# A change to a kernel

A Trainium2 kernel in raw Bass. Each change is traced through the code before it is run; then its result is given, and at the end why.

## The inputs

From the reference program:

~~~python
kernel_name = 'mk_hybrid_d1_jaxref_r8_99d317'
~~~

The reference program's inputs, by name, type and shape:

~~~text
L0_attn_a_x: float32 [16, 512, 128]
L0_attn_a_qkv_w: float32 [128, 384]
L0_attn_a_qkv_b: float32 [384]
L0_attn_a_out_w: float32 [128, 128]
L0_attn_a_out_b: float32 [128]
L0_attn_b_W_in: float32 [512, 128]
L0_attn_b_W_x: float32 [40, 256]
L0_attn_b_W_dt: float32 [256, 8]
L0_attn_b_b_dt: float32 [256]
L0_attn_b_A_log: float32 [256, 16]
L0_attn_b_W_bc: float32 [32, 256]
L0_attn_b_W_zy: float32 [256, 256]
L0_attn_b_W_mix: float32 [256, 256]
L0_attn_b_D: float32 [256]
L0_attn_b_ln_gamma: float32 [256]
L0_attn_b_ln_beta: float32 [256]
L0_attn_b_W_out: float32 [128, 256]
L0_ffn_router_w: float32 [8, 128]
L0_ffn_gate_w: float32 [8, 128, 256]
L0_ffn_gate_b: float32 [8, 256]
L0_ffn_up_w: float32 [8, 128, 256]
L0_ffn_up_b: float32 [8, 256]
L0_ffn_down_w: float32 [8, 256, 128]
L0_ffn_down_b: float32 [8, 128]
~~~

## The kernel

This version passes the check below. Parts that the changes do not touch are left out, as marked.

~~~python
from contextlib import ExitStack
import numpy as np
import concourse.bass as bass
from concourse import mybir
P = 128
F32 = mybir.dt.float32
BF16 = mybir.dt.bfloat16
U32 = mybir.dt.uint32
ALU = mybir.AluOpType
ACT = mybir.ActivationFunctionType
AX = mybir.AxisListType.X
B, T, DM = 16, 512, 128
TB = T // P
NH, HD = 16, 8
HG = 4
SCALE = HD ** -0.5
PARTS = 3
SLOTS = PARTS * PARTS
QR = SLOTS * HD
BIAS = 96
K_SLOTS = ((5, 7), (1, 8), (2, 4))
QUAD = 4
NE, DF = 8, 256
FB = DF // P
DI, NS, DR = 256, 16, 8
DB = DI // P
GC = 32
NK = P // GC
NCB = DI // GC
NM = NS // NK
NG = NM * NCB
NP = NG // 2
QP = NP // NM
PROD = 8
ITERS, STEP, EPS = 8, 0.99, 1e-5
TH = T // 2
HB = TH // P
RING = (0, 1, 2, 4)
NHID = 4
PE_Z, PE_X, PE_V, PE_BC, PE_U, PE_C = 3, 5, 7, 8, 10, 15
DVE_VAR, DVE_NORM, DVE_Y, DVE_BC, DVE_BCN, DVE_DU = 3, 4, 6, 8, 9, 10
POOL_SKIP = 15
AHEAD = 2
MAX_AT = 3
PE_START, ACT_START = (1, 2, 3), (4, 7)
DVE_START = ((1,), (2,), (3,), (4, 5), (6,), (7,), (8,), (9,))
FIRST = (tuple((m, j) for j in range(2) for m in range(NM))
         + tuple((m, j) for m in (2, 0, 1, 3) for j in range(2, QP)))
FIRST_BANK = (0, 1, 2) * 4 + RING
FIRST_PROD = (0, 1, 2, 4, 3, 6, 7, 5, 2, 3, 0, 1, 7, 0, 6, 7)
FIRST_SUMS = (0, 2, 4, 1, 3)
FIRST_SUM_AT = (8, 9, 10, 15)
FIRST_REP_AT = (3, 4, 7, 8)
REP_BANK = (5, 6, 7, 4)
BATCH = 2
NB = NP // BATCH
LAG = 3
SUM_AT = (6, 7, 7, 11, 13)
LATE_AT = (1, 2, 3)
class Place:
    def __init__(self, seq, section, turn=0):
        self.seq, self.section, self.turn = seq, section, turn
class Signal:
    def __init__(self, sem, before, turn, behind, unit=1):
        self.sem, self.n, self.unit = sem, (before, turn, behind), unit
        self.seen = [0, 0, 0]
        self.total = before + ITERS * turn + behind
    def up(self, at):
        self.seen[at.section] += 1
        return self.unit
    def count(self, at, k):
        before, turn, _ = self.n
        skipped = (0, before, before + ITERS * turn)[at.section]
        value = at.seq * (self.total * self.unit) + (skipped + k) * self.unit
        return value + at.turn * (turn * self.unit) if at.section == 1 else value
    def last(self, at):
        return self.count(at, self.seen[at.section])
def hybrid_kernel(nc, t, out):
    with ExitStack() as ctx:
        sems = []
        def sb(name, shape, dt=F32):
            return ctx.enter_context(nc.sbuf_tensor(name, shape, dt))
        def signal(name, before=0, turn=0, behind=0, unit=1):
            s = Signal(ctx.enter_context(nc.semaphore(name)), before, turn, behind, unit)
            sems.append((name, s))
            return s
        ps = ctx.enter_context(nc.psum_tensor("ps", [P, 8, 512], F32))
        WEIGHTS = {
# ... lines 89 to 125 left out
        def piece(n):
            at, used[0] = used[0], used[0] + n
            assert used[0] <= NG * T
            return region[:, at:at + n]
# ... lines 130 to 142 left out
        def ring(at, n):
            return work[:, at * T:(at + n) * T].rearrange("p (k t) -> p k t", t=T)
        slots = piece(2 * TB * NH * QR // 2).bitcast(BF16).rearrange(
            "p (k b h s c) -> p k b h s c", k=2, b=TB, h=NH, s=SLOTS)
        heads_flat = piece(QUAD * 2 * T // 2)
        heads = heads_flat.bitcast(BF16).rearrange("p (h k t) -> p h k t", h=QUAD, k=2)
        left = piece(2 * TB * DM)
        xnT_next = piece(T)
# ... lines 151 to 159 left out
        rsum = sb("rsum", [P, TB, HG])
        attn = work[:, 6 * T:7 * T].rearrange("p (b c) -> p b c", b=TB)
        attnT = work[:, 7 * T:8 * T]
        rt = sb("rt", [P, 8, TB, NE])
        top = sb("top", [P, TB, 8])
        topi = sb("topi", [P, TB, 8], U32)
        topf = sb("topf", [P, TB, 8])
        rs = sb("rs", [P, 4, TB])
        xn = work[:, 7 * T:8 * T].rearrange("p (b c) -> p b c", b=TB)
        gs = ring(0, 2)
        hid = ring(2, 4).rearrange("p (e f) t -> p e f t", f=FB)
        acc = work[:, 6 * T:7 * T].rearrange("p (b c) -> p b c", b=TB)
        yT = sb("yT", [P, DB, T + 1])
        x_mixed = sb("x_mixed", [P, TB, DI])
        skip_u = sb("skip_u", [P, 2, HB, DI])
        u_sb = sb("u_sb", [P, HB, DI])
        x_bc = sb("x_bc", [P, TB, 2 * NS])
        cT = sb("cT", [NE, T])[:]
        delta = sb("delta", [P, TB, DI])
        sp = [scr[:, 1024 * k:1024 * (k + 1)] for k in range(4)]
        bcq = sb("bcq", [P, TB, 2, NS])
        bcn = sb("bcn", [P, 2, HB, 2, NS])
        ss = sb("ss", [P, TB * 2])
        nrm = sb("nrm", [P, TB * 2])
        rn = sb("rn", [P, TB * 2])
        du = sb("du", [P, 2, HB, DI])
        crep = sb("crep", [P, 2, NM, TH])
        hst = work[:, 0:NHID * T].rearrange("p (k t) -> p k t", t=T)
        prod = work[:, NHID * T:].rearrange("p (k t) -> p k t", t=T)
        yscT = sb("yscT", [P, DB, TH])
        vn = yscT[:].rearrange("p h t -> p (h t)").rearrange("p (b d) -> p b d", b=HB)
        ytmp = sb("ytmp", [P, DB, TH])
        gz = ring(0, 2)
        gy = ring(2, 2)
        loaded = ctx.enter_context(nc.semaphore("loaded"))
        prepared = ctx.enter_context(nc.semaphore("prepared"))
        folded = ctx.enter_context(nc.semaphore("folded"))
        fold_kept = ctx.enter_context(nc.semaphore("fold_kept"))
        prep_a = ctx.enter_context(nc.semaphore("prep_a"))
        prepared_v = ctx.enter_context(nc.semaphore("prepared_v"))
        x_loaded = signal("x_loaded", 1, unit=16)
        x_free = signal("x_free", 1)
        experts_loaded = ctx.enter_context(nc.semaphore("experts_loaded"))
        out_ready = signal("out_ready", behind=1)
        stored = signal("stored", behind=1, unit=16)
        vchain = signal("vchain", 44, 8, 20)
        class Norm:
            def __init__(self, name, *n):
                self.var = signal(name + "_var", *n)
                self.std = signal(name + "_std", *n)
                self.xn = signal(name + "_xn", *(TB * k for k in n))
                self.turned = signal(name + "_turned", *n)
                self.xnT = signal(name + "_xnT", *n)
        nchain = signal("nchain", 7)
        n_att, n_moe, n_ssm = Norm("na", 1), Norm("nm", 1, 0, 1), Norm("ns", 1)
        qkv_done = signal("qkv_done", 2)
        qkv_taken = signal("qkv_taken", 2)
        rot_done = signal("rot_done", 1)
        heads_zero = signal("heads_zero", 1)
        part_done = signal("part_done", PARTS)
        repeated_a = signal("repeated_a", PARTS)
        repeated_v = signal("repeated_v", 1)
        qk_turned = signal("qk_turned", NH)
        qk_copied = signal("qk_copied", NH)
        v_zero = signal("v_zero", 1)
        v_ready = signal("v_ready", 1)
        scored = signal("scored", NH * TB)
        maxed = signal("maxed", NH * TB)
        max_parts = signal("max_parts", NH)
        max_turned = signal("max_turned", NH)
        max_copied = signal("max_copied", NH)
        rescored = signal("rescored", NH * TB)
        exped = signal("exped", NH * TB)
        weighed = signal("weighed", NH)
        o_copied = signal("o_copied", NH // HG)
        o_turned = signal("o_turned", NH // HG)
        o_normed = signal("o_normed", NH // HG)
        a_turned = signal("a_turned", 1)
        a_copied = signal("a_copied", 1)
        projected = signal("projected", 1)
        x1_ready = signal("x1_ready", 1)
        routed = signal("routed", 1, 0, 1)
        r_shift = signal("r_shift", 1, 0, 1)
        r_exp = signal("r_exp", 1, 0, 1)
        r_comb = signal("r_comb", 1, 0, 1)
        c_turned = signal("c_turned", 1, 0, 1)
        comb_copied = signal("comb_copied", 1, 0, 1)
        biased = signal("biased", 1, 0, 1)
        nf = NE * FB
        gated = signal("gated", nf, 0, nf)
        upped = signal("upped", nf, 0, nf)
        silued = signal("silued", nf, 0, nf)
        hidden = signal("hidden", nf, 0, nf)
        downed = signal("downed", NE, 0, NE)
        summed = signal("summed", NE, 0, NE)
        dl_done = signal("dl_done", 1)
        xmix_done = signal("xmix_done", 1)
        x_mixed_a = signal("x_mixed_a", 1)
        dl_abs = signal("dl_abs", 1)
        dl_relu = signal("dl_relu", 1)
        dl_exp = signal("dl_exp", 1)
        dl_slope = signal("dl_slope", 1)
        dl_ln = signal("dl_ln", 1)
        dl_ready = signal("dl_ready", 1)
        dl_rep = signal("dl_rep", NCB)
        da_ready = signal("da_ready", NP)
        da_cut = signal("da_cut", NB)
        y_ready = signal("y_ready", 1, 2, 2)
        front, once, looped = (2, 2, 0), (1, 2, 0), (0, 2, 0)
        bc_done = signal("bc_done", *once)
        ss_done = signal("ss_done", *once)
        nrm_done = signal("nrm_done", *once)
        bc_normed = signal("bc_normed", *once)
        u_done = signal("u_done", *looped)
        du_done = signal("du_done", *once)
        sq_done = signal("sq_done", *once)
        u_copied = signal("u_copied", *looped)
        skip_done = signal("skip_done", *front)
        c_rep = signal("c_rep", *front)
        c_copied = signal("c_copied", *front)
        filled = signal("filled", NM, 2 * NM, NM - 1)
        filled_a = signal("filled_a", 1)
        scan = (1, 2, 1)
        b_done = signal("b_done", *(NP * n for n in scan))
        scanned = signal("scanned", *(NP * n for n in scan))
        ended = [signal(f"ended{k}", NP // NHID, NP // NHID, unit=16) for k in range(NHID)]
        prod_done = signal("prod_done", *(NP * n for n in scan))
# ... lines 287 to 301 left out
        bank = lambda n: ps[:, n, :]
        blocks = lambda n: ps[:, n, :].rearrange("p (b c) -> p b c", b=TB)
        wide = ps[:, 5:7, :].rearrange("p k c -> p (k c)").rearrange("p (b c) -> p b c", b=TB)
        turned = ps[0:QR, 5, :].bitcast(BF16).rearrange("p (k t) -> p k t", k=2)
        qk_slots = slots.rearrange("p k b h s c -> p k (b h) s c")
        half5 = ps[:, 5, :].rearrange("p (b c) -> p b c", b=HB)
# ... lines 308 to 310 left out
        def begin_with(start, steps):
            seen = [list(s.seen) for _, s in sems]
            for step in range(steps):
                start(Place(0, 0), step)
            for (_, s), before in zip(sems, seen):
                s.seen[:] = before
# ... lines 317 to 326 left out
            eng.dma_start(down_b[:], t["down_b"]).then_inc(stored.sem, 16)
            for dst, name in ((gate_w, "gate_w"), (up_w, "up_w"), (down_w, "down_w")):
                eng.dma_start(dst[:], t[name]).then_inc(experts_loaded, 16)
            def keep_ends(at, ks, slots):
                for p, (m, j) in enumerate(slots):
                    g = NCB * m + 2 * j
                    eng.wait_ge(scanned.sem, scanned.count(at, NP * ks + p + 1))
                    eng.dma_start(
                        hend[:, g:g + 2],
                        hst[:, p % NHID, :].rearrange("p (s t) -> p s t", s=2)[:, :, TH - 1],
                        allow_slow_non_contiguous=True).then_inc(ended[p % NHID].sem, ended[p % NHID].up(at))
            def loop_ends(b):
                keep_ends(Place(b, 0), 0, FIRST)
                with eng.Fori(0, ITERS) as i:
                    keep_ends(Place(b, 1, i), 1, [divmod(p, QP) for p in range(NP)])
            with eng.Fori(0, B - 1) as b:
                loop_ends(b)
                eng.wait_ge(x_free.sem, b + 1)
                eng.dma_start(x_in[:], x_t[b + 1]).then_inc(x_loaded.sem, 16)
                eng.wait_ge(out_ready.sem, b + 1)
                eng.dma_start(out_t[b], x_out).then_inc(stored.sem, 16)
            begun = [list(e.seen) for e in ended]
            for e in ended:
                e.seen[:] = (0, 0, 0)
            loop_ends(B - 1)
            assert begun == [list(e.seen) for e in ended]
            eng.wait_ge(x_free.sem, B)
            eng.dma_start(x_in[:], x_t[B - 1]).then_inc(x_loaded.sem, 16)
            eng.wait_ge(out_ready.sem, B)
            eng.dma_start(out_t[B - 1], x_out).then_inc(stored.sem, 16)
            eng.wait_ge(stored.sem, 16 * (B + 1))
            eng.wait_ge(experts_loaded, 16 * 3)
            x_loaded.seen[0] = x_free.n[0]
            stored.seen[2] = 1
        @block.tensor
        def _(eng):
            def keep_busy(n, to):
                for _ in range(n):
                    eng.transpose(ps[:, to, 0:P], ident[:], ident[:])
            def turn_norm(at, n, dst):
                for tb in range(TB):
                    eng.wait_ge(n.xn.sem, n.xn.count(at, tb + 1))
                    mm = eng.transpose(dst[:, tb, :], xn[:, tb, :], ident[:])
                mm.then_inc(n.turned.sem, n.turned.up(at))
            def start(at, step):
                if step == 0:
                    turn_norm(at, n_att, blocks(5))
                if step in (1, 2):
                    if step == 1:
                        eng.wait_ge(n_att.xnT.sem, n_att.xnT.count(at, 1))
                    else:
                        eng.wait_ge(qkv_taken.sem, qkv_taken.count(at, 1))
                    for k in range(2):
                        tb = 2 * (step - 1) + k
                        mm = eng.matmul(ps[:, 4 + k, 0:3 * DM], xnT_next[:, tb * P:(tb + 1) * P],
                                        w["qkv_w"][:], start=True, stop=True)
                    mm.then_inc(qkv_done.sem, qkv_done.up(at))
            def attention(at):
                def turn_head(h):
                    if h == 0:
                        eng.wait_ge(repeated_a.sem, repeated_a.count(at, PARTS))
                        eng.wait_ge(repeated_v.sem, repeated_v.count(at, 1))
                    else:
                        eng.wait_ge(qk_copied.sem, qk_copied.count(at, h))
                    for k in range(2):
                        for tb in range(TB):
                            mm = eng.transpose(
                                turned[:, k, tb * P:(tb + 1) * P],
                                slots[:, k, tb, h].rearrange("p s c -> p (s c)"), ident_b[:])
                    mm.then_inc(qk_turned.sem, qk_turned.up(at))
                def score(h, qb):
                    u = TB * h + qb
                    if qb == 0:
                        eng.wait_ge(qk_copied.sem, qk_copied.count(at, h + 1))
                    if u >= 3:
                        eng.wait_ge(maxed.sem, maxed.count(at, u - 2))
                    q, k = heads[0:BIAS, h % QUAD, 0], heads[0:BIAS, h % QUAD, 1]
                    mm = eng.matmul(bank(u % 3), q[:, qb * P:(qb + 1) * P], k,
                                    start=True, stop=True)
                    mm.then_inc(scored.sem, scored.up(at))
                def turn_max(h):
                    eng.wait_ge(max_parts.sem, max_parts.count(at, h + 1))
                    if h > 0:
                        eng.wait_ge(max_copied.sem, max_copied.count(at, h))
                    for tb in range(TB):
                        mm = eng.matmul(ps[BIAS:BIAS + 2, 6, tb * P:(tb + 1) * P],
                                        smax_b[:, h % 2, tb, :], ident_b[:],
                                        start=(tb == 0), stop=(tb == TB - 1))
                    mm.then_inc(max_turned.sem, max_turned.up(at))
                def rescore(h, kb):
                    u = TB * h + kb
                    if kb == 0:
                        eng.wait_ge(max_copied.sem, max_copied.count(at, h + 1))
                    if u >= 2:
                        eng.wait_ge(exped.sem, exped.count(at, u - 1))
                    q, k = heads[0:BIAS + 2, h % QUAD, 0], heads[0:BIAS + 2, h % QUAD, 1]
                    mm = eng.matmul(bank(3 + u % 2), k[:, kb * P:(kb + 1) * P], q,
                                    start=True, stop=True)
                    mm.then_inc(rescored.sem, rescored.up(at))
                def weigh(c, kb):
                    eng.wait_ge(exped.sem, exped.count(at, TB * (HG * c + HG - 1) + kb + 1))
                    if c == 0 and kb == 0:
                        eng.wait_ge(v_ready.sem, v_ready.count(at, 1))
                    if c > 0 and kb == 0:
                        eng.wait_ge(o_normed.sem, o_normed.count(at, c))
                    for j in range(HG):
                        mm = eng.matmul(ps[32 * j:32 * j + 32, 7, :],
                                        vaug[:, kb, HG * c + j, :], probsT[:, j, kb, :],
                                        start=(kb == 0), stop=(kb == TB - 1))
                    mm.then_inc(weighed.sem, weighed.up(at))
                def turn_out(c):
                    eng.wait_ge(o_copied.sem, o_copied.count(at, c + 1))
                    for tb in range(TB):
                        mm = eng.transpose(blocks(7)[:, tb, :], oT[:, tb * P:(tb + 1) * P], ident[:])
                    mm.then_inc(o_turned.sem, o_turned.up(at))
                keep_busy(9, 0)
                turn_head(0)
                keep_busy(12, 0)
                turn_head(1)
                for h in range(NH + AHEAD + 2):
                    behind = h - AHEAD
                    for b in range(TB):
                        if h < NH:
                            score(h, b)
                        if b == MAX_AT - 1 and 1 <= h <= NH:
                            turn_max(h - 1)
                        if behind >= HG and behind % HG == 0:
                            weigh(behind // HG - 1, b)
                        if 0 <= behind < NH:
                            rescore(behind, b)
                    if h + 2 < NH:
                        turn_head(h + 2)
                    if behind > HG and behind % HG == 1:
                        turn_out(behind // HG - 1)
                eng.wait_ge(o_normed.sem, o_normed.count(at, NH // HG))
                for tb in range(TB):
                    mm = eng.transpose(blocks(7)[:, tb, :], attn[:, tb, :], ident[:])
# ... lines 464 to 551 left out
            def repeat_delta(at, cb):
                for tb in range(TB):
                    for k in range(NK):
                        mm = eng.matmul(
                            blocks(REP_BANK[cb % 4])[GC * k:GC * (k + 1), tb, :],
                            delta[:, tb, GC * cb:GC * (cb + 1)], ident[:],
                            start=(tb == 0), stop=(tb == TB - 1))
                mm.then_inc(dl_rep.sem, dl_rep.up(at))
# ... lines 560 to 591 left out
            def tokens(hf, tb, shift=1):
                at = (hf * HB + tb) * P + shift
                return slice(at, at + P)
            def front_x(at, hf, kf):
                eng.wait_ge(c_copied.sem, c_copied.count(at, kf))
                for tb in range(HB):
                    eng.matmul(ps[:, 7, tb * 32:(tb + 1) * 32], ident[:], x_bc[:, hf * HB + tb, :],
                               start=(tb == 0), stop=False)
                for tb in range(HB):
                    eng.matmul(half6[:, tb, :], ident[:], x_mixed[:, hf * HB + tb, :],
                               start=(tb == 0), stop=False)
# ... lines 603 to 610 left out
            def front_u(at, hf, kf):
                for tb in range(HB):
                    for h in range(DB):
                        mm = eng.matmul(half6[:, tb, :], yT[:, h, tokens(hf, tb)], mix_y[:, h, :],
                                        start=False, stop=(tb == HB - 1 and h == DB - 1))
                mm.then_inc(u_done.sem, u_done.up(at))
            def front_c(at, hf, kf):
                if at.section == 1:
                    eng.wait_ge(bc_normed.sem, bc_normed.count(at, kf + 1))
                    eng.wait_ge(du_done.sem, du_done.count(at, kf + 1))
                    eng.wait_ge(u_copied.sem, u_copied.count(at, kf + 1))
                repeat_c(at, hf, 6)
# ... lines 623 to 633 left out
            def back_d(at, hf, kb):
                eng.wait_ge(skip_done.sem, skip_done.count(at, kb - 1))
                for tb in range(HB):
                    eng.matmul(half5[:, tb, :], ident[:], skip_u[:, hf, tb, :],
                               start=(tb == 0), stop=False)
# ... lines 639 to 646 left out
            def back_v(at, hf, kb):
                eng.wait_ge(v_done.sem, v_done.count(at, kb + 1))
                for h in range(DB):
                    for tb in range(HB):
                        mm = eng.transpose(ps[:, 5, h * TH + tb * P:h * TH + (tb + 1) * P],
                                           vn[:, tb, h * P:(h + 1) * P], ident[:])
                mm.then_inc(vt_done.sem, vt_done.up(at))
# ... lines 654 to 704 left out
            def gate_y(hf, e):
                for h in range(DB):
                    mm = eng.matmul(ps[:, 6 + e, hf * TH:(hf + 1) * TH],
                                    w["w_zy"][:, h, e * P:(e + 1) * P],
                                    yT[:, h, hf * TH:(hf + 1) * TH],
                                    start=False, stop=(hf == 1 and h == DB - 1))
                return mm
            def gate_x():
                for e in range(DB):
                    eng.matmul(bank(6 + e), w["w_in_z"][:, e * P:(e + 1) * P], xnT[:],
                               start=True, stop=False)
# ... lines 716 to 726 left out
            eng.wait_ge(stored.sem, 16)
            eng.wait_ge(loaded, 16 * n_loads)
            eng.wait_ge(prepared, 1)
            for h in range(DB):
                eng.matmul(ps[:, 0, 0:DI], early["w_in_c"][:, h, :], early["w_mix"][:, h, :],
                           start=(h == 0), stop=(h == DB - 1))
            for h in range(DB):
                eng.matmul(ps[:, 1, 0:2 * NS], early["w_in_c"][:, h, :], early["w_x"][:, h, DR:DR + 2 * NS],
                           start=(h == 0), stop=(h == DB - 1))
            for h in range(DB):
                mm = eng.matmul(ps[0:DR, 2, 0:P], early["w_x"][:, h, 0:DR], early["w_in_c"][:, h, :],
                                start=(h == 0), stop=(h == DB - 1))
            mm.then_inc(folded, 1)
            eng.wait_ge(fold_kept, 1)
            eng.matmul(ps[:, 3, 0:DI], low_in, early["w_dt"], start=True, stop=True).then_inc(folded, 1)
            eng.wait_ge(fold_kept, 2)
            begin_with(start, len(PE_START))
            with eng.Fori(0, B) as b:
                at = Place(b, 0)
                attention(at)
                mixture(at)
                ssm_inputs(at)
                with eng.Fori(0, ITERS) as i:
                    turn = Place(b, 1, i)
                    scan_unit(turn, 1, 0, 0, 0)
                    scan_unit(turn, 0, 1, 1, 1)
                at = Place(b, 2)
                scan_unit(at, 1, 0, 0, None)
                back_d(at, 1, 1)
                back_z(at, 1, 1)
                keep_busy(16, 1)
                back_v(at, 1, 1)
                keep_busy(4, 1)
                ssm_output(at)
                mixture(at, Place(b + 1, 0))
        @block.scalar
        def _(eng):
            def root(at, n):
                eng.wait_ge(n.var.sem, n.var.count(at, 1))
                eng.activation(std[:], meanvar[:, :, 1], ACT.Sqrt, bias=eps[:]
                    ).then_inc(n.std.sem, n.std.up(at))
            def copy_turned(at, n, dst, src):
                eng.wait_ge(n.turned.sem, n.turned.count(at, 1))
                eng.activation(dst, src, ACT.Copy).then_inc(n.xnT.sem, n.xnT.up(at))
            def start(at, step):
                if step == 0:
                    root(at, n_att)
                if step == 1:
                    copy_turned(at, n_att, xnT_next, bank(5))
                if step >= 2:
                    part = step - 2
                    eng.wait_ge(part_done.sem, part_done.count(at, part + 1))
                    s = PARTS * part
                    eng.activation(qk_slots[:, 0, :, s + 1:s + 3, :],
                                   qk_slots[:, 0, :, s:s + 1, :].broadcast_to([P, TB * NH, 2, HD]),
                                   ACT.Copy).then_inc(repeated_a.sem, repeated_a.up(at))
            def attention(at):
                def copy_head(h):
                    eng.wait_ge(qk_turned.sem, qk_turned.count(at, h + 1))
                    if h == 0:
                        eng.wait_ge(heads_zero.sem, heads_zero.count(at, 1))
                    if h >= QUAD:
                        eng.wait_ge(rescored.sem, rescored.count(at, TB * (h - QUAD + 1)))
                    eng.activation(heads[0:QR, h % QUAD], turned, ACT.Copy
                                   ).then_inc(qk_copied.sem, qk_copied.up(at))
                def copy_max(h):
                    eng.wait_ge(max_turned.sem, max_turned.count(at, h + 1))
                    eng.activation(heads[BIAS:BIAS + 2, h % QUAD, 0], ps[BIAS:BIAS + 2, 6, :],
                                   ACT.Copy).then_inc(max_copied.sem, max_copied.up(at))
                def exp(h, kb):
                    eng.wait_ge(rescored.sem, rescored.count(at, TB * h + kb + 1))
                    if h >= HG and h % HG == 0:
                        eng.wait_ge(weighed.sem, weighed.count(at, h - HG + kb + 1))
                    eng.activation(probsT[:, h % HG, kb, :], bank(3 + (TB * h + kb) % 2), ACT.Exp,
                                   scale=SCALE).then_inc(exped.sem, exped.up(at))
                def copy_out(c):
                    eng.wait_ge(weighed.sem, weighed.count(at, TB * (c + 1)))
                    eng.activation(oT, bank(7), ACT.Copy).then_inc(o_copied.sem, o_copied.up(at))
                copy_head(0)
                copy_head(1)
                for h in range(NH + AHEAD + 2):
                    behind = h - AHEAD
                    for b in range(TB):
                        if b == MAX_AT and 1 <= h <= NH and h % 2 == 0:
                            copy_max(h - 1)
                        if 0 <= behind < NH:
                            exp(behind, b)
                    if behind >= HG and behind % HG == 0:
                        copy_out(behind // HG - 1)
                    if h + 2 < NH:
                        copy_head(h + 2)
                eng.wait_ge(a_turned.sem, a_turned.count(at, 1))
                eng.activation(attnT, bank(7), ACT.Copy).then_inc(a_copied.sem, a_copied.up(at))
            def mixture(at, coming=None):
                root(at, n_moe)
                copy_turned(at, n_moe, xnT[:], bank(4))
                eng.wait_ge(r_shift.sem, r_shift.count(at, 1))
                eng.activation(rt[:, 1], rt[:, 0], ACT.Exp).then_inc(r_exp.sem, r_exp.up(at))
                def silu(u):
                    e, f = divmod(u, FB)
                    eng.wait_ge(gated.sem, gated.count(at, u + 1))
                    if u >= 2:
                        eng.wait_ge(hidden.sem, hidden.count(at, u - 1))
                    eng.activation(gs[:, u % 2, :], bank(u % 2), ACT.Silu,
                                                 bias=w["gate_b"][:, e, f:f + 1]
                                                     ).then_inc(silued.sem, silued.up(at))
                for u in range(4):
                    silu(u)
                eng.wait_ge(c_turned.sem, c_turned.count(at, 1))
                eng.activation(cT, ps[0:NE, 5, :], ACT.Copy
                    ).then_inc(comb_copied.sem, comb_copied.up(at))
                for u in range(4, NE * FB):
                    silu(u)
                    if coming is not None and u in ACT_START:
                        start(coming, ACT_START.index(u))
                if coming is not None:
                    for step in range(len(ACT_START), 2 + PARTS):
                        start(coming, step)
            def ssm_inputs(at):
                root(at, n_ssm)
                eng.activation(exp_one[:], one[:], ACT.Exp)
                copy_turned(at, n_ssm, xnT[:], bank(4))
                eng.wait_ge(dl_done.sem, dl_done.count(at, 1))
                eng.activation(sp[1], ps[:, 5:7, :].rearrange("p h t -> p (h t)"), ACT.Abs
                               ).then_inc(dl_abs.sem, dl_abs.up(at))
                eng.wait_ge(dl_abs.sem, dl_abs.count(at, 1))
                eng.activation(sp[1], sp[1], ACT.Exp, scale=-1.0).then_inc(dl_exp.sem, dl_exp.up(at))
                eng.wait_ge(dl_exp.sem, dl_exp.count(at, 1))
                eng.activation(delta[:].rearrange("p b c -> p (b c)"), sp[1], ACT.Identity, bias=one[:], scale=-0.5
                               ).then_inc(dl_slope.sem, dl_slope.up(at))
                eng.activation(sp[3], sp[1], ACT.Ln, bias=one[:]).then_inc(dl_ln.sem, dl_ln.up(at))
                eng.wait_ge(bc_done.sem, bc_done.count(at, 1))
                eng.activation(bcq[:].rearrange("p b k n -> p (b k n)"), ps[:, 7, 0:TB * 2 * NS],
                               ACT.Square).then_inc(sq_done.sem, sq_done.up(at))
                eng.wait_ge(xmix_done.sem, xmix_done.count(at, 1))
                eng.activation(x_mixed[:].rearrange("p b c -> p (b c)"),
                               ps[:, 0:2, :].rearrange("p k c -> p (k c)"), ACT.Copy
                               ).then_inc(x_mixed_a.sem, x_mixed_a.up(at))
                eng.activation(x_bc[:].rearrange("p b c -> p (b c)"), ps[:, 7, 0:P], ACT.Copy)
                eng.wait_ge(ss_done.sem, ss_done.count(at, 1))
                eng.activation(nrm[:], ss[:], ACT.Sqrt).then_inc(nrm_done.sem, nrm_done.up(at))
                eng.activation(exp_one[:], one[:], ACT.Exp)
                eng.wait_ge(du_done.sem, du_done.count(at, 1))
                eng.wait_ge(bc_normed.sem, bc_normed.count(at, 1))
                fill(at, 0, NM - 1, 0)
                fill(at, 0, NM - 1, 1).then_inc(filled_a.sem, filled_a.up(at))
                eng.wait_ge(c_rep.sem, c_rep.count(at, 1))
                eng.activation(crep[:, 0].rearrange("p m t -> p (m t)"),
                               ps[:, 2:4, :].rearrange("p k c -> p (k c)"), ACT.Copy
                               ).then_inc(c_copied.sem, c_copied.up(at))
                for p, (m, j) in enumerate(FIRST):
                    for cb in (2 * j, 2 * j + 1):
                        eng.wait_ge(dl_rep.sem, dl_rep.count(at, cb + 1))
# ... lines 880 to 884 left out
            def front_square(at, hf, kf):
                eng.wait_ge(bc_done.sem, bc_done.count(at, kf + 1))
                eng.activation(bcq[:, 0:HB].rearrange("p b k n -> p (b k n)"), ps[:, 7, 0:HB * 2 * NS],
                               ACT.Square).then_inc(sq_done.sem, sq_done.up(at))
            def front_keep(at, hf, kf):
                eng.wait_ge(du_done.sem, du_done.count(at, kf + 1))
                eng.activation(u_sb[:], half6, ACT.Copy).then_inc(u_copied.sem, u_copied.up(at))
            def front_root(at, hf, kf):
                eng.wait_ge(ss_done.sem, ss_done.count(at, kf + 1))
                eng.activation(nrm[:, 0:HB * 2], ss[:, 0:HB * 2], ACT.Sqrt).then_inc(nrm_done.sem, nrm_done.up(at))
            def front_c(at, hf, kf):
                eng.wait_ge(c_rep.sem, c_rep.count(at, kf + 1))
                eng.activation(crep[:, hf].rearrange("p m t -> p (m t)"),
                               ps[:, 6:8, :].rearrange("p k c -> p (k c)"), ACT.Copy
                               ).then_inc(c_copied.sem, c_copied.up(at))
            def fill(at, hf, m, tb):
                for k in range(NK):
                    n = NK * m + k
                    ins = eng.activation(
                        scan_in[:, m, tb, :, k, :], du[:, hf, tb, :].rearrange("p (e c) -> p e c", c=GC),
                        ACT.Copy, scale=bcn[:, hf, tb, 0, n:n + 1])
                return ins
            def front_fill(at, hf, ks, kf):
                eng.wait_ge(du_done.sem, du_done.count(at, kf + 1))
                eng.wait_ge(bc_normed.sem, bc_normed.count(at, kf + 1))
                eng.wait_ge(b_done.sem, b_done.count(at, NP * ks + QP))
                fill(at, hf, 0, 0)
                fill(at, hf, 0, 1).then_inc(filled.sem, filled.up(at))
                front_c(at, hf, kf)
            def back_sum(at, hf, kb):
                eng.wait_ge(nsummed.sem, nsummed.count(at, LAG + NB * kb))
                eng.activation(yscT[:].rearrange("p h t -> p (h t)"), bank(3),
                                                 ACT.Copy).then_inc(ysc_copied.sem, ysc_copied.up(at))
            def back_keep(at, hf, kb):
                for h in range(DB):
                    ins = eng.activation(ytmp[:, h, :], yT[:, h, hf * TH + 1:(hf + 1) * TH + 1],
                                         ACT.Identity, bias=beta_s[:, h:h + 1], scale=1.0 - STEP)
                ins.then_inc(ytmp_done.sem, ytmp_done.up(at))
            def back_root(at, hf, kb):
                eng.wait_ge(zvar.sem, zvar.count(at, kb + 1))
                eng.activation(std[:, 0:HB], meanvar[:, 0:HB, 1], ACT.Sqrt, bias=eps[:]
                    ).then_inc(zstd.sem, zstd.up(at))
            def back_v(at, hf, kb):
                eng.wait_ge(znmr.sem, znmr.count(at, kb + 1))
                for tb in range(HB):
                    ins = eng.activation(vn[:, tb, :], half5[:, tb, :], ACT.Identity,
                                         bias=nmr[:, tb:tb + 1], scale=rstd[:, tb:tb + 1])
                ins.then_inc(v_done.sem, v_done.up(at))
            def back_last(at, hf, kb):
                eng.wait_ge(vt_done.sem, vt_done.count(at, kb + 1))
                for h in range(DB):
                    ins = eng.activation(yT[:, h, hf * TH + 1:(hf + 1) * TH + 1],
                                         ps[:, 5, h * TH:(h + 1) * TH], ACT.Identity,
                                         bias=w["beta"][:, h:h + 1], scale=w["gamma"][:, h:h + 1])
                ins.then_inc(y_ready.sem, y_ready.up(at))
# ... lines 940 to 963 left out
            def ssm_output(at):
                for e in range(DB):
                    eng.wait_ge(z2_done.sem, z2_done.count(at, e + 1))
                    eng.activation(gz[:, e, :], bank(6 + e), ACT.Silu
                                   ).then_inc(z2_silu.sem, z2_silu.up(at))
            eng.wait_ge(loaded, 16 * n_loads)
            eng.activation(decay[:], w["a_log"][:], ACT.Exp).then_inc(prep_a, 1)
            eng.wait_ge(folded, 1)
            eng.activation(x_mix[:], ps[:, 0, 0:DI], ACT.Copy)
            eng.activation(x_bcw[:], ps[:, 1, 0:2 * NS], ACT.Copy)
            eng.activation(low_in, ps[0:DR, 2, 0:P], ACT.Copy).then_inc(fold_kept, 1)
            eng.wait_ge(folded, 2)
            eng.activation(x_dt[:], ps[:, 3, 0:DI], ACT.Copy).then_inc(fold_kept, 1)
            eng.wait_ge(prepared, 1)
            begin_with(start, 2 + PARTS)
            with eng.Fori(0, B) as b:
# ... lines 980 to 987 left out
                eng.activation(crep[:, 1].rearrange("p m t -> p (m t)"),
                               ps[:, 6:8, :].rearrange("p k c -> p (k c)"), ACT.Copy
                               ).then_inc(c_copied.sem, c_copied.up(at))
                with eng.Fori(0, ITERS) as i:
# ... lines 992 to 1003 left out
        def _(eng):
            def hold(eng):
                holds.append(len(holds))
                eng.memset(held[:, holds[-1]:holds[-1] + 1], 0.0)
# ... lines 1008 to 1017 left out
            def norm(at, n, src):
                moments(at, src, n.var)
                scale(at, n, src, vchain)
# ... lines 1021 to 1028 left out
            def start(at, step):
# ... lines 1030 to 1035 left out
                if step == 2:
# ... lines 1037 to 1040 left out
                    eng.memset(heads_flat[64:BIAS], 0.0)
                    eng.memset(heads[BIAS:BIAS + 2, :, 1], -1.0
                        ).then_inc(heads_zero.sem, heads_zero.up(at))
                if step in (3, 4):
# ... lines 1045 to 1055 left out
                    ta = rtmp[:, 0].rearrange("p b (h j) -> p b h j", j=4)
                    tc = rtmp[:, 1].rearrange("p b (h j) -> p b h j", j=4)
                    angles = [w[n][:].rearrange("p b (o j) -> p b o j", o=1).broadcast_to([P, TB, 2 * NH, 4])
                              for n in ("cosine", "sine")]
                    for half, (first, second, op) in enumerate(((even, odd, ALU.subtract), (odd, even, ALU.add))):
                        eng.tensor_tensor(ta, first, angles[0], ALU.mult)
                        eng.tensor_tensor(tc, second, angles[1], ALU.mult
                            ).then_inc(nchain.sem, nchain.up(at))
                        eng.wait_ge(nchain.sem, nchain.last(at))
                        ins = eng.tensor_tensor(r[:, half], ta, tc, op)
                        if half == 0:
                            ins.then_inc(nchain.sem, nchain.up(at))
                            eng.wait_ge(nchain.sem, nchain.last(at))
                    ins.then_inc(rot_done.sem, rot_done.up(at))
                first = [qk_slots[:, :, :, PARTS * n, :] for n in range(PARTS)]
                full = rot.rearrange("p b (k h c) -> p k b h c", k=2, c=HD)
                rest = left.rearrange("p (k n c) -> p k n c", k=2, c=HD)
                if step == 6:
                    eng.wait_ge(rot_done.sem, rot_done.count(at, 1))
                    eng.tensor_copy(slots[:, :, :, :, 0, :], full
                        ).then_inc(part_done.sem, part_done.up(at))
                    eng.wait_ge(part_done.sem, part_done.count(at, 1))
                    eng.tensor_tensor(left.rearrange("p (k b h c) -> p k b h c", k=2, b=TB, c=HD), full,
                                      slots[:, :, :, :, 0, :], ALU.subtract
                                          ).then_inc(nchain.sem, nchain.up(at))
                    eng.wait_ge(nchain.sem, nchain.last(at))
                if step == 7:
                    eng.tensor_copy(first[1], rest).then_inc(part_done.sem, part_done.up(at))
                    eng.wait_ge(part_done.sem, part_done.count(at, 2))
                    eng.tensor_tensor(first[2], rest, first[1], ALU.subtract
                        ).then_inc(part_done.sem, part_done.up(at))
                if step == 8:
                    for part, (low, high) in enumerate(K_SLOTS):
                        if part == PARTS - 1:
                            eng.wait_ge(part_done.sem, part_done.count(at, PARTS))
                        ins = eng.tensor_copy(
                            qk_slots[:, 1, :, low:high + 1:high - low, :],
                            qk_slots[:, 1, :, PARTS * part:PARTS * part + 1, :].broadcast_to([P, TB * NH, 2, HD]))
                    ins.then_inc(repeated_v.sem, repeated_v.up(at))
                if step == 9:
                    eng.wait_ge(v_zero.sem, v_zero.count(at, 1))
                    eng.memset(vaug[:, :, :, HD:HD + 1], 1.0).then_inc(nchain.sem, nchain.up(at))
                    eng.wait_ge(nchain.sem, nchain.last(at))
                    eng.tensor_copy(
                        vaug[:, :, :, 0:HD], qkv[:, :, 2 * DM:].rearrange("p b (h c) -> p b h c", c=HD)
                            ).then_inc(v_ready.sem, v_ready.up(at))
            def attention(at):
                def rowmax(h, qb):
                    u = TB * h + qb
                    eng.wait_ge(scored.sem, scored.count(at, u + 1))
                    eng.tensor_reduce(smax[:, h % 2, qb:qb + 1], bank(u % 3), AX, ALU.max
                                      ).then_inc(maxed.sem, maxed.up(at))
                def split_max(h):
                    eng.wait_ge(maxed.sem, maxed.count(at, TB * (h + 1)))
                    high = smax_b[:, h % 2, :, 0]
                    eng.tensor_copy(high, smax[:, h % 2, :]).then_inc(vchain.sem, vchain.up(at))
                    eng.wait_ge(vchain.sem, vchain.last(at))
                    eng.tensor_tensor(smax_b[:, h % 2, :, 1], smax[:, h % 2, :], high, ALU.subtract
                                      ).then_inc(max_parts.sem, max_parts.up(at))
                def copy_max(h):
                    eng.wait_ge(max_turned.sem, max_turned.count(at, h + 1))
                    eng.tensor_copy(heads[BIAS:BIAS + 2, h % QUAD, 0], ps[BIAS:BIAS + 2, 6, :]
                                    ).then_inc(max_copied.sem, max_copied.up(at))
                def normalise(c):
                    eng.wait_ge(o_turned.sem, o_turned.count(at, c + 1))
                    o = blocks(7).rearrange("p b (j r) -> p b j r", r=32)
                    eng.reciprocal(rsum[:], o[:, :, :, HD]).then_inc(vchain.sem, vchain.up(at))
                    eng.wait_ge(vchain.sem, vchain.last(at))
                    dst = attn[:, :, c * HG * HD:(c + 1) * HG * HD].rearrange("p b (j r) -> p b j r", r=HD)
                    eng.tensor_tensor(
                        dst, o[:, :, :, 0:HD],
                        rsum[:].rearrange("p b (j o) -> p b j o", o=1).broadcast_to([P, TB, HG, HD]),
                        ALU.mult).then_inc(o_normed.sem, o_normed.up(at))
                for h in range(NH + AHEAD + 2):
                    behind = h - AHEAD
                    for qb in range(TB):
                        if qb == MAX_AT and 1 <= h <= NH and h % 2 == 1:
                            copy_max(h - 1)
                        if h < NH:
                            rowmax(h, qb)
                    if h < NH:
                        split_max(h)
                    if behind > HG and behind % HG == 1:
                        normalise(behind // HG - 1)
                eng.wait_ge(projected.sem, projected.count(at, 1))
                eng.tensor_tensor(x_res[:], blocks(6), x_res[:], ALU.add
                    ).then_inc(x1_ready.sem, x1_ready.up(at))
            def mixture(at, dst, ready, coming=None):
                norm(at, n_moe, x_res)
                eng.wait_ge(routed.sem, routed.count(at, 1))
                logits = ps[:, 5, 0:TB * NE].rearrange("p (b e) -> p b e", b=TB)
                per_token = lambda v: v.rearrange("p (b o) -> p b o", o=1).broadcast_to([P, TB, NE])
                eng.tensor_reduce(rs[:, 0], logits, AX, ALU.max).then_inc(vchain.sem, vchain.up(at))
                eng.wait_ge(vchain.sem, vchain.last(at))
                eng.tensor_tensor(rt[:, 0], logits, per_token(rs[:, 0]), ALU.subtract
                    ).then_inc(r_shift.sem, r_shift.up(at))
                eng.wait_ge(r_exp.sem, r_exp.count(at, 1))
                eng.tensor_reduce(rs[:, 1], rt[:, 1], AX, ALU.add).then_inc(vchain.sem, vchain.up(at))
                eng.wait_ge(vchain.sem, vchain.last(at))
                eng.reciprocal(rs[:, 2], rs[:, 1]).then_inc(vchain.sem, vchain.up(at))
                eng.wait_ge(vchain.sem, vchain.last(at))
                eng.tensor_tensor(rt[:, 2], rt[:, 1], per_token(rs[:, 2]), ALU.mult
                    ).then_inc(vchain.sem, vchain.up(at))
                eng.wait_ge(vchain.sem, vchain.last(at))
                hold(eng)
                for tb in range(TB):
                    ins = eng.max(top[:, tb, :], rt[:, 2, tb, :])
                ins.then_inc(vchain.sem, vchain.up(at))
                eng.wait_ge(vchain.sem, vchain.last(at))
                hold(eng)
                for tb in range(TB):
                    ins = eng.max_index(topi[:, tb, :], top[:, tb, :], rt[:, 2, tb, :])
                ins.then_inc(vchain.sem, vchain.up(at))
                eng.wait_ge(vchain.sem, vchain.last(at))
                eng.tensor_copy(topf[:], topi[:]).then_inc(vchain.sem, vchain.up(at))
                eng.wait_ge(vchain.sem, vchain.last(at))
                numbers = w["experts"][:].rearrange("p (o e) -> p o e", o=1).broadcast_to([P, TB, NE])
                eng.tensor_tensor(rt[:, 3], numbers, topf[:, :, 0:1].broadcast_to([P, TB, NE]), ALU.is_equal)
                eng.tensor_tensor(
                    rt[:, 4], numbers, topf[:, :, 1:2].broadcast_to([P, TB, NE]), ALU.is_equal
                        ).then_inc(vchain.sem, vchain.up(at))
                eng.wait_ge(vchain.sem, vchain.last(at))
                eng.tensor_tensor(rt[:, 5], rt[:, 3], rt[:, 4], ALU.add
                    ).then_inc(vchain.sem, vchain.up(at))
                eng.wait_ge(vchain.sem, vchain.last(at))
                eng.tensor_tensor(rt[:, 6], rt[:, 5], rt[:, 2], ALU.mult
                    ).then_inc(vchain.sem, vchain.up(at))
                eng.wait_ge(vchain.sem, vchain.last(at))
                eng.tensor_reduce(rs[:, 3], rt[:, 6], AX, ALU.add).then_inc(vchain.sem, vchain.up(at))
                eng.wait_ge(vchain.sem, vchain.last(at))
                eng.tensor_scalar(rs[:, 1], rs[:, 3], 1e-9, None, ALU.add
                    ).then_inc(vchain.sem, vchain.up(at))
                eng.wait_ge(vchain.sem, vchain.last(at))
                eng.reciprocal(rs[:, 2], rs[:, 1]).then_inc(vchain.sem, vchain.up(at))
                eng.wait_ge(vchain.sem, vchain.last(at))
                eng.tensor_tensor(rt[:, 7], rt[:, 6], per_token(rs[:, 2]), ALU.mult
                    ).then_inc(r_comb.sem, r_comb.up(at))
                def hide(u):
                    e, f = divmod(u, FB)
                    eng.wait_ge(upped.sem, upped.count(at, u + 1))
# ... lines 1196 to 1302 left out
            def front_bc(at, hf, kf):
                eng.wait_ge(sq_done.sem, sq_done.count(at, kf + 1))
                eng.tensor_reduce(ss[:, 0:HB * 2], bcq[:, 0:HB].rearrange("p b k n -> p (b k) n"),
                                                 AX, ALU.add).then_inc(ss_done.sem, ss_done.up(at))
            def front_norm(at, hf, kf):
                normalise_bc(at, kf + 1, bcn[:, hf].rearrange("p b k n -> p (b k) n"), HB)
            def front_du(at, hf, kf):
                eng.wait_ge(u_done.sem, u_done.count(at, kf + 1))
                eng.tensor_tensor(du[:, hf], half6, delta[:, hf * HB:(hf + 1) * HB, :],
                                                 ALU.mult).then_inc(du_done.sem, du_done.up(at))
            def back_var(at, hf, kb):
                eng.wait_ge(z_done.sem, z_done.count(at, kb + 1))
                moments(at, half5, zvar, HB)
            def back_norm(at, hf, kb):
                eng.wait_ge(zstd.sem, zstd.count(at, kb + 1))
                eng.reciprocal(rstd[:, 0:HB], std[:, 0:HB]).then_inc(vchain.sem, vchain.up(at))
                eng.wait_ge(vchain.sem, vchain.last(at))
                eng.scalar_tensor_tensor(
                    out=nmr[:, 0:HB], in0=meanvar[:, 0:HB, 0], scalar=-1.0, in1=rstd[:, 0:HB],
                    op0=ALU.mult, op1=ALU.mult).then_inc(znmr.sem, znmr.up(at))
# ... lines 1323 to 1413 left out
            def skip(at, hf, kf):
                eng.wait_ge(u_copied.sem, u_copied.count(at, kf + 1))
                eng.tensor_tensor(
                    skip_u[:, hf], u_sb[:],
                    w["skip"][:].rearrange("p (o c) -> p o c", o=1).broadcast_to([P, HB, DI]),
                    ALU.mult).then_inc(skip_done.sem, skip_done.up(at))
# ... lines 1420 to 1436 left out
            def product(at, hf, p, m, to):
                eng.tensor_tensor(
                    prod[:, to, :].rearrange("p (s t) -> p s t", s=2),
                    hst[:, p % NHID, :].rearrange("p (s t) -> p s t", s=2),
                    crep[:, hf, m, :].rearrange("p (o t) -> p o t", o=1).broadcast_to([P, 2, TH]),
                    ALU.mult).then_inc(prod_done.sem, prod_done.up(at))
# ... lines 1443 to 1464 left out
def _rows(a):
    return np.ascontiguousarray(a.reshape(-1, P, a.shape[-1]).transpose(1, 0, 2))
def kernel(**inputs):
# ... lines 1468 to 1476 left out
    sel = np.tile(np.eye(GC, dtype=np.float32), (NK, 1))
# ... lines 1478 to 1498 left out
    for name, v in arrays.items():
        v = np.ascontiguousarray(v)
        in_map["in_" + name] = v
        tensors[name] = nc.dram_tensor("in_" + name, v.shape, F32, kind="ExternalInput").ap()
    out = nc.dram_tensor("out", (B, T, DM), F32, kind="ExternalOutput").ap()
# ... lines 1504 to 1507 left out
~~~

## The check

Each version is built for the chip and then run in the instruction-level simulator with its race detector on. The run must end, and the outputs must be finite and agree with the reference within bounds. A version can fail by a data race, a semaphore race, a deadlock, NaN or inf, wrong values, a read of memory that it has not written, or a refusal by the build. The simulator fills memory that was never written with NaN and refuses most reads of bytes that still belong to an earlier tile. The race detector takes semaphore waits and drains, with what follows from them, as order. Queue order serves between TensorE's matmuls and transposes, except in the row-tile case below; on another engine it does not order a compute instruction's write after an earlier compute instruction's read, whatever the distance. It also counts as data races, when nothing orders them, two engines on one PSUM bank and 32-partition quadrant, reads included; two matmuls from different row tiles of one tiling mode into one bank and quadrant; and two Pool instructions in which different Q7 cores both read or both write the same 16 partitions, the cores being counted from each operand's start partition. A wait on an engine's compute instruction covers its earlier compute instructions. Most reads of SBUF or PSUM bytes last written under another tensor's name are refused, padding included.

## Change 1, to the kernel above

~~~diff
--- before.py
+++ after.py
@@ -220,7 +220,8 @@
         repeated_a = signal("repeated_a", PARTS)
         repeated_v = signal("repeated_v", 1)
         qk_turned = signal("qk_turned", NH)
-        qk_copied = signal("qk_copied", NH)
+        q_copied = signal("q_copied", NH)
+        k_copied = signal("k_copied", NH)
         v_zero = signal("v_zero", 1)
         v_ready = signal("v_ready", 1)
         scored = signal("scored", NH * TB)
@@ -387,7 +388,8 @@
                         eng.wait_ge(repeated_a.sem, repeated_a.count(at, PARTS))
                         eng.wait_ge(repeated_v.sem, repeated_v.count(at, 1))
                     else:
-                        eng.wait_ge(qk_copied.sem, qk_copied.count(at, h))
+                        eng.wait_ge(q_copied.sem, q_copied.count(at, h))
+                        eng.wait_ge(k_copied.sem, k_copied.count(at, h))
                     for k in range(2):
                         for tb in range(TB):
                             mm = eng.transpose(
@@ -397,7 +399,8 @@
                 def score(h, qb):
                     u = TB * h + qb
                     if qb == 0:
-                        eng.wait_ge(qk_copied.sem, qk_copied.count(at, h + 1))
+                        eng.wait_ge(q_copied.sem, q_copied.count(at, h + 1))
+                        eng.wait_ge(k_copied.sem, k_copied.count(at, h + 1))
                     if u >= 3:
                         eng.wait_ge(maxed.sem, maxed.count(at, u - 2))
                     q, k = heads[0:BIAS, h % QUAD, 0], heads[0:BIAS, h % QUAD, 1]
@@ -787,8 +790,8 @@
                         eng.wait_ge(heads_zero.sem, heads_zero.count(at, 1))
                     if h >= QUAD:
                         eng.wait_ge(rescored.sem, rescored.count(at, TB * (h - QUAD + 1)))
-                    eng.activation(heads[0:QR, h % QUAD], turned, ACT.Copy
-                                   ).then_inc(qk_copied.sem, qk_copied.up(at))
+                    eng.activation(heads[0:QR, h % QUAD, 0], turned[:, 0], ACT.Copy
+                                   ).then_inc(q_copied.sem, q_copied.up(at))
                 def copy_max(h):
                     eng.wait_ge(max_turned.sem, max_turned.count(at, h + 1))
                     eng.activation(heads[BIAS:BIAS + 2, h % QUAD, 0], ps[BIAS:BIAS + 2, 6, :],
@@ -1116,6 +1119,12 @@
                     eng.wait_ge(max_turned.sem, max_turned.count(at, h + 1))
                     eng.tensor_copy(heads[BIAS:BIAS + 2, h % QUAD, 0], ps[BIAS:BIAS + 2, 6, :]
                                     ).then_inc(max_copied.sem, max_copied.up(at))
+                def copy_keys(h):
+                    eng.wait_ge(qk_turned.sem, qk_turned.count(at, h + 1))
+                    if h >= QUAD:
+                        eng.wait_ge(rescored.sem, rescored.count(at, TB * (h - QUAD + 1)))
+                    eng.tensor_copy(heads[0:QR, h % QUAD, 1], turned[:, 1]
+                                    ).then_inc(k_copied.sem, k_copied.up(at))
                 def normalise(c):
                     eng.wait_ge(o_turned.sem, o_turned.count(at, c + 1))
                     o = blocks(7).rearrange("p b (j r) -> p b j r", r=32)
@@ -1126,9 +1135,13 @@
                         dst, o[:, :, :, 0:HD],
                         rsum[:].rearrange("p b (j o) -> p b j o", o=1).broadcast_to([P, TB, HG, HD]),
                         ALU.mult).then_inc(o_normed.sem, o_normed.up(at))
+                copy_keys(0)
+                copy_keys(1)
                 for h in range(NH + AHEAD + 2):
                     behind = h - AHEAD
                     for qb in range(TB):
+                        if qb == 1 and 1 <= h <= NH - 2:
+                            copy_keys(h + 1)
                         if qb == MAX_AT and 1 <= h <= NH and h % 2 == 1:
                             copy_max(h - 1)
                         if h < NH:
~~~

### Trace

1. The diff, hunk by hunk.
- Hunk 1: signal `qk_copied` (NH = 16 per sequence) is replaced by `q_copied` and `k_copied`, 16 each.
- Hunk 2: TensorE `turn_head(h)`, h > 0, waits on both signals at count h before rewriting `turned` (PSUM bank 5).
- Hunk 3: TensorE `score(h, 0)` waits on both at count h + 1 before reading `heads`.
- Hunk 4: ScalarE `copy_head` copies only `turned[:, 0]` into `heads[0:QR, h % QUAD, 0]` and raises `q_copied`.
- Hunk 5: new VectorE `copy_keys(h)` copies `turned[:, 1]` into `heads[0:QR, h % QUAD, 1]` and raises `k_copied`.
- Hunk 6: `copy_keys(0)` and `copy_keys(1)` go ahead of the VectorE loop, `copy_keys(h + 1)` at qb == 1 for h = 1..14.

2. Signal counts. `copy_keys` runs for heads 0 and 1, then h + 1 = 2..15: 16 increments, equal to NH. `copy_head` runs for 0 and 1, then h + 2 for h = 0..13: also 16. Each signal has one producing engine, so each count names one instruction. For sequence 0, `turn_head(1)` waits for 1 on both and `turn_head(15)` for 15. For sequence b the values are offset by 16·b, as `qk_copied` was. One semaphore more is allocated; the full list is partly left out, and the growth is one. The counts agree.

3. Shapes and operands. `turned = ps[0:QR, 5, :].bitcast(BF16).rearrange("p (k t) -> p k t", k=2)`, with QR = 9·8 = 72. Bank 5 holds 512 fp32 = 1024 bf16 per partition, so `turned` is [72, 2, 512]. `heads` is 4·2·512/2 = 2048 fp32 = 4096 bf16, seen as [P, 4, 2, 512]. Each half copy is [72, 512] bf16 to [72, 512] bf16, starting at partition 0. The VectorE copy has one PSUM input and writes SBUF. The operands are legal. `turn_head` writes both halves under the name `ps` (`for k in range(2)`) before `mm.then_inc(qk_turned.sem, ...)`, so the read finds written bytes.

4. Where do the two halves lie in PSUM? `turned[:, 0]` is bytes 0..1023 of bank 5 and `turned[:, 1]` is bytes 1024..2047 of the same bank. Both cover partitions 0..71, which are quadrants 0, 1 and part of 2. The Trainium skill, page "PSUM — Partial Sum Buffer", states that two different engines on one bank and quadrant collide, a ScalarE read with a VectorE read included, even on disjoint columns. The check counts the same pair as a data race, reads included. So the two copies need an order between them.

5. Is ScalarE's read ordered with VectorE's read of the same head? Head 0:
- ScalarE `copy_head(0)`: `wait_ge(qk_turned, 1)`, `wait_ge(heads_zero, 1)`, then the activation reading `turned[:, 0]`.
- VectorE `copy_keys(0)`: `wait_ge(qk_turned, 1)`, then the `tensor_copy` reading `turned[:, 1]`.

`heads_zero` is raised by the VectorE memset in `start` step 2, long before `copy_keys(0)`. It covers only VectorE instructions up to that memset, so it says nothing of the new copy. VectorE does not wait on `q_copied`, and ScalarE does not wait on `k_copied`. A chain through TensorE cannot help: the only waits on those signals are in `turn_head(1)` and `score(0, 0)`, which need both copies done and so lie after both. Both engines are released by the same increment of `qk_turned`. The two reads of bank 5, quadrants 0 to 2, are unordered on every schedule.

6. Later heads. Head 1: both copies wait only on `qk_turned` ≥ 2, and each follows its own engine's head-0 copy; unordered again. Head 8: `copy_head(8)` (end of ScalarE trip h = 6) and `copy_keys(8)` (VectorE trip h = 7, qb = 1) both wait on `qk_turned` ≥ 9 and `rescored` ≥ 4·5 = 20. VectorE has also passed `scored` ≥ 29 in `rowmax(7, 0)`, but `score(7, 0)` waited on `q_copied` ≥ 8, which is head 7's copy, not head 8's. `max_turned` for `copy_max(6)` comes at qb = 3, after the key copy. Head 15: the same, with `score(14, 0)` covering `q_copied` ≥ 15, one short of the 16 needed. No head is ordered.

7. Can the new waits deadlock before the conflict? `qk_turned` ≥ 1 comes from `turn_head(0)`, which waits on `repeated_a` and `repeated_v`; both are raised in `start`, ahead of `attention` on their engines. `copy_keys(1)` needs `turn_head(1)`, which needs both head-0 copies, each blocked only on `turn_head(0)`. In the loop, for h ≥ 1, `turn_head(h + 2)` at the end of TensorE trip h needs `k_copied` ≥ h + 2, that is `copy_keys(h + 1)` in VectorE trip h at qb == 1. That copy needs `turn_head(h + 1)` (end of trip h − 1) and stands behind `rowmax(h, 0)`, which needs `score(h, 0)`, issued earlier in trip h. For h = 3, `copy_keys(4)` needs `rescored` ≥ 4: `rescore(0, 3)` in TensorE trip 2, already issued. Meanwhile `score(3, 3)`, u = 15, needs `maxed` ≥ 13, which is `rowmax(3, 0)`, ahead of the key copy. For h = 14, `copy_keys(15)` needs `rescored` ≥ 48, head 11, TensorE trip 13. Every wait points backwards; there is no cycle.

8. SBUF side of `copy_keys`. The memset `heads_flat[64:BIAS]` covers partitions 64..95, and the key copy writes partitions 0..71, so 64..71 overlap. `copy_keys(0)` has no `heads_zero` wait. The cover is indirect: `repeated_v` is raised by a later VectorE instruction (step 8), which covers the earlier memset; `turn_head(0)` waits on it, and `copy_keys(0)` waits on `qk_turned` ≥ 1. That chain closes it. Reuse of slot `h % QUAD`: the last readers of head h − 4's keys are `score` and `rescore`, and `rescored` ≥ TB·(h − 3) covers both, being a wait on a later TensorE instruction. TensorE's rewrite of bank 5 is closed by the two waits of hunk 2. VectorE neighbours `rowmax` (banks 0..2, `smax`) and `copy_max` (partitions 96..97) touch other bytes. The next users of bank 5 after attention lie in `mixture`, partly left out and not judged here.

9. Weighing. Counts, shapes, written bytes, slot reuse and progress all close. The one open fault is steps 4 to 6: ScalarE's read of `turned[:, 0]` and VectorE's read of `turned[:, 1]` on bank 5, quadrants 0 to 2, with no wait between them. It holds on every schedule and is met at head 0 of sequence 0, the first time the changed code runs. The forecast is a data race of the PSUM bank-conflict kind.

Verdict before the run: it fails with a data race (chance of passing: 3 in 100).

### Result

The version failed with a data race.

~~~text
PsumBankConflict: PSUM bank conflict (core 0): Activation READ(ps) and the earlier DVE READ(ps) both use PSUM bank 5, partitions 0-31, and nothing orders them: the earlier instruction is DVE instruction #46 and engine Activation is only synchronized with DVE instructions through #43.
Prior Instruction I-4109 : DVE TensorCopy wait:S[qk_turned]>=R[DVE_tmp_4106] out=[dt.bfloat16@da_set+9728:[[32768, 72], [1, 512]]] in=[dt.bfloat16@ps_set+5632:[[8192, 72], [1, 512]]]  update:S[k_copied]++1
Current Instruction I-3071 : ACT Activation wait:S[heads_zero]>=R[Activation_tmp_3068] out=[dt.bfloat16@da_set+9216:[[32768, 72], [1, 512]]] in=[dt.bfloat16@ps_set+5120:[[8192, 72], [1, 512]], 0, 1, 0] func=ActivationFunctionType.Copy  update:S[q_copied]++1
~~~

## Trying a fix

Steps 4 to 6 found this fault: the Activation READ(ps) is `copy_head` on `turned[:, 0]`, the earlier DVE READ(ps), #46, is `copy_keys` on `turned[:, 1]`, both in bank 5. Activation's cover of DVE stops at #43. One engine's copy must wait for the other's.

~~~diff
--- before.py
+++ after.py
@@ -1121,4 +1121,5 @@
                                     ).then_inc(max_copied.sem, max_copied.up(at))
                 def copy_keys(h):
+                    eng.wait_ge(q_copied.sem, q_copied.count(at, h + 1))
                     eng.wait_ge(qk_turned.sem, qk_turned.count(at, h + 1))
                     if h >= QUAD:
~~~

Each key copy now follows the query copy of its head, and `turn_head` still waits for both before rewriting bank 5. The risk is a cycle: `copy_keys(h + 1)` in VectorE trip h needs `copy_head(h + 1)`, which ends ScalarE trip h - 1 and needs only `rowmax(h - 1, 0)` and earlier VectorE work. Counts do not change, since only a wait is added. What remains is a hidden fault in left-out lines, which weighs little. Chance of passing: 90 in 100.

The patched version passed the check.

The pass bears out the missing order: `copy_keys` now waits for `q_copied`. It cures the fault in the checked model (not run on a chip) and keeps the division, but gives up overlapping the two halves of a head. A `k_copied` wait in ScalarE's `copy_head` was another place, not run. The forecast's "needs only `rowmax(h - 1, 0)`" is false for h ≥ 2: `turn_head(h + 1)` also needs `copy_keys(h)`, at qb == 1.

## Why change 1 failed

The rule is in the check and in the Trainium skill, page "PSUM — Partial Sum Buffer", which agree: two engines on one bank and quadrant need an order, reads of disjoint columns included. The original kernel was protected because ScalarE alone copied `turned`.

A chip would be harmed where the reads overlap: that page reports `PSUM_COLLISION`, status 1004 and wrong read data (not run on a chip).

The trace in hindsight. The forecast of the change was right; steps 4 and 5 decided it. One phrase in step 5 is false: "the only waits on those signals are in `turn_head(1)` and `score(0, 0)`". Such waits stand in 15 `turn_head` and 16 `score` calls per sequence; those two are merely the first, all follow both head-0 copies, and the finding stands. The failing run stopped at head 0, so it did not test the later heads of step 6 or the progress of step 7. The patched version ran to the end with one wait more, which agrees with step 7 and with the counts of step 2. Step 2's semaphore allowance rested on a partly left-out list; the build accepted it. No second fault showed.

To carry over. When a PSUM evacuation is divided between ScalarE and VectorE, compute the bank and quadrants of each part: disjoint columns of one bank and quadrant, released by one semaphore, still conflict. A wait of one part on the other cures it, once every wait ahead of the first part is shown not to need the second. A division by whole turns, chained through the producer's waits, also keeps one reader on the bank at a time.
